# A change to a kernel

A Trainium2 kernel in raw Bass. Each change is traced through the code before it is run; then its result is given, and at the end why.

## The inputs

From the reference program:

~~~python
kernel_name = 'mk_vit_tower_d1_tok_img1024_r4_ebd50e'
~~~

The reference program's inputs, by name, type and shape:

~~~text
x: float32 [64, 3, 256, 256]
L0_tok_scharr: float32 [2, 1, 3, 3]
L0_attn_w: float32 [256]
L0_attn_u: float32 [256]
L0_attn_time_mix_k: float32 [1, 1, 256]
L0_attn_time_mix_v: float32 [1, 1, 256]
L0_attn_time_mix_r: float32 [1, 1, 256]
L0_attn_Wk: float32 [256, 256]
L0_attn_Wv: float32 [256, 256]
L0_attn_Wr: float32 [256, 256]
L0_attn_Wo: float32 [256, 256]
L0_ffn_Wg: float32 [8, 256]
L0_ffn_ln_scale: float32 [8, 256]
L0_ffn_ln_bias: float32 [8, 256]
L0_ffn_W1: float32 [8, 256, 64]
L0_ffn_b1: float32 [8, 64]
L0_ffn_W2: float32 [8, 64, 256]
L0_ffn_b2: float32 [8, 256]
~~~

## The kernel

This version passes the check below. Parts that the changes do not touch are left out, as marked.

~~~python
import concourse.bass as bass
from concourse import mybir
from contextlib import ExitStack
F32 = mybir.dt.float32
F32R = mybir.dt.float32r
BF16 = mybir.dt.bfloat16
ALU = mybir.AluOpType
ACT = mybir.ActivationFunctionType
AXIS_X = mybir.AxisListType.X
GRAY_WEIGHTS = (0.2989, 0.587, 0.114)
LN_EPS = 1e-5
NEVER = -1e38
BONUS_CAP = 40.0
MASK_OUT = -float(2 ** 40)
LOAD, GRAY, EDGE, WKV, PROJ, FFN = range(6)
UNROLL = 4
SETUP_PARAMS, SETUP_CONV = 7, 7
SETUP_PROJECTIONS, SETUP_EXPERTS, SETUP_ALL = 11, 20, 23
CLEARED_B2, CLEARED_IDENT, CLEARED_TAPS, CLEARED_MASK = 1, 3, 7, 17
class Step:
    def __init__(self, j, u, pairs):
        self.j, self.u, self.pairs = j, u, pairs
    def first(self):
        return isinstance(self.j, int) and UNROLL * self.j + self.u == 0
    def has(self, stage):
        return not isinstance(self.j, int) or 0 <= UNROLL * self.j + self.u - stage < self.pairs
    def buf(self, stage, n=2):
        return (self.u - stage) % n
    def count(self, stage, per_pair, k, back=0):
        v = self.j * (UNROLL * per_pair) + (per_pair * (self.u - stage - back) + k)
        return min(max(0, v), per_pair * self.pairs) if isinstance(v, int) else v
    def dma_count(self, stage, dmas, n=2, back=0):
        v = self.j * (UNROLL // n * 16 * dmas) + 16 * dmas * ((self.u - stage - back) // n + 1)
        return max(0, v) if isinstance(v, int) else v
def vision_layer(nc, x, scharr, w, u, time_mix_k, time_mix_v, time_mix_r, Wk, Wv, Wr, Wo,
                 Wg, ln_scale, ln_bias, W1, b1, W2, b2, out):
    B, NCOL, T, D = x.shape
    E, _, H = W1.shape
    P = 128
    PAIRS = B // 2
    HALF = T // P
    CH = D // P
    NB = HALF * 2
    NM = E * H // P
    assert T == 256 and D == 256 and NCOL == 3 and E == 8 and E * H == 512
    assert PAIRS % UNROLL == 0 and PAIRS // UNROLL >= 2
    ROW_W, ROW_U, ROW_TM = 0, 2, (4, 6, 8)
    ROW_SCALE, ROW_BIAS, ROW_B1 = 10, 10 + E * CH, 10 + 2 * E * CH
    ROWS = ROW_B1 + NM
    ROW_TILE = 32
    TILES = T // ROW_TILE
    PITCH = D + 2
    IMAGE = (T + 2) * PITCH
    TAPS = 3 * ROW_TILE + 6
    X_DMAS = 10
    x_planes = x.rearrange("n c h w -> (n c) h w")
    gray_dram = nc.dram_tensor("gray_dram", [2, 2, T + 2, PITCH], F32).ap()
    with ExitStack() as ctx:
        def sb(name, shape, dt=F32):
            return ctx.enter_context(nc.sbuf_tensor(name, shape, dt))
        def sem(name):
            return ctx.enter_context(nc.semaphore(name))
# ... lines 63 to 69 left out
        step_diff = sb("step_diff", [P, NB, T])
        mixed = [sb(f"mixed_{n}", [P, NB, T]) for n in "kvr"]
        gap = sb("gap", [P, NB, T])
        v_sb = sb("v_sb", [P, NB, T])
        gate = sb("gate", [P, NB, T])
        max_state = sb("max_state", [P, NB, T + 1])
        den_state = sb("den_state", [P, NB, T + 1])
        num_state = sb("num_state", [P, NB, T + 1])
        fresh = sb("fresh", [P, NB, T + 1])
        decay = sb("decay", [P, NB, T + 1])
        bonus = sb("bonus", [P, NB, T])
        den = sb("den", [P, NB, T])
        abs_a = sb("abs_a", [P, HALF, 2 * D])
        rwkv = sb("rwkv", [P, NB, T])
        resid = [sb(f"resid{i}", [P, NB, D]) for i in range(4)]
        normed2 = sb("normed2", [P, NB, D])
        normed2_t = sb("normed2_t", [P, CH, 2, T])
        route = sb("route", [P, NB, P], BF16)
        route_t = sb("route_t", [P, 2, T], BF16)
        hidden = sb("hidden", [P, NM, 2, T])
        stats = [sb(f"stats{i}", [P, NB, 6]) for i in range(2)]
        moments = [sb(f"moments{i}", [P, NB, 2]) for i in range(2)]
        log_var = [sb(f"log_var{i}", [P, NB]) for i in range(2)]
        rstd = [sb(f"rstd{i}", [P, NB]) for i in range(2)]
        neg_shift = sb("neg_shift", [P, NB])
        best = sb("best", [P, NB])
        rank = sb("rank", [P, NB, E])
        best_rank = sb("best_rank", [P, NB])
        ident = sb("ident", [P, P])
        ident_bf = sb("ident_bf", [P, P], BF16)
        taps = sb("taps", [P, 3, ROW_TILE])
        conv_w = sb("conv_w", [P, 2, ROW_TILE])
        params = sb("params", [P, ROWS])
        w_t = [sb(f"w_{n}_t", [P, CH, D]) for n in "kvro"]
        wg_t = sb("wg_t", [P, CH, ROW_TILE])
        logits_t = sb("logits_t", [P, P])
        w1_t = sb("w1_t", [P, CH, E * H])
        b1_full = sb("b1_full", [P, NM])
        w2_sb = sb("w2_sb", [P, NM, D])
        b2_parts = sb("b2_parts", [P, D], BF16)
        mask_rows = sb("mask_rows", [P, E * H], BF16)
        exp_w = sb("exp_w", [P, CH])
        neg_exp_w = sb("neg_exp_w", [P, CH])
        cap_less_u = sb("cap_less_u", [P, CH])
        cap = sb("cap", [P, 1])
        eps = sb("eps", [P, 2])
        descending = sb("descending", [P, E])
        scharr_dj = sb("scharr_dj", [P, 6])
        w_raw = [(gate, bonus)[i // 2][:, 2 * (i % 2):2 * (i % 2) + 2, :] for i in range(4)]
        wg_raw = edge[3][0:E, 0, :]
        params_raw = edge[3][0:ROWS, 1, 0:P]
        b2_raw = edge[3][:, 2, :]
        b2_rest = edge[3][:, 3, :]
        b2_mid = den_state[:, 0, 0:128].bitcast(BF16)
        w1_raw = hidden[:, 0:2, :, :].rearrange("p a b c -> p a (b c)")
        bank = [ctx.enter_context(nc.psum_tensor(f"bank{i}", [P, 512], F32)) for i in range(8)]
        BANK_EDGE, BANK_WO, BANK_K, BANK_V, BANK_R = (3, 5, 1, 2), (0, 1), (7, 1), (4, 1), (3, 2)
        BANK_HIDDEN, BANK_NORMED2, BANK_Y, BANK_NORMED = (4, 6, 7, 5), (4, 7), (3, 0), (7, 4)
        BANK_LOGITS_T, BANK_LOGITS, BANK_ROUTE, BANK_W = 6, 4, 5, (4, 6, 7, 0)
        logits = bank[BANK_LOGITS][:, 0:P].rearrange("p (b e) -> p b e", b=NB)[:, :, 0:E]
        route_ps = bank[BANK_ROUTE][:, 0:256].bitcast(BF16)
        params_ps, wg_ps, b1_ps = bank[0][:, 0:ROWS], bank[6][:, 0:CH * E], bank[6][:, 64:64 + NM * E]
        planes_in = [sem(f"planes_in{i}") for i in range(2)]
        s_params_in, s_scharr_dj_in, s_borders = sem("params_in"), sem("scharr_dj_in"), sem("borders")
        s_wo_in = sem("wo_in")
        s_w_in, s_wg_in, s_w1_in, s_w2_in = sem("w_in"), sem("wg_in"), sem("w1_in"), sem("w2_in")
        s_b2_in = sem("b2_in")
        s_cleared, s_built = sem("cleared"), sem("built")
        s_dve_setup, s_act_setup, s_pe_setup = sem("dve_setup"), sem("act_setup"), sem("pe_setup")
        gray_out = [sem(f"gray_out{i}") for i in range(2)]
        s_rows_loaded = sem("rows_loaded")
        stored = [sem(f"stored{i}") for i in range(4)]
        s_red_blue, s_gray = sem("red_blue"), sem("gray_done")
        s_edge_ps, s_abs, s_edge = sem("edge_ps"), sem("abs"), sem("edge_done")
        s_stats, s_moments, s_log_var, s_rstd = [[sem(f"{n}{i}") for i in range(2)] for n in (
            "stats", "moments", "log_var", "rstd")]
        s_shift, s_normed, s_normed_ps, s_normed_t = sem("shift"), sem("normed"), sem("normed_ps"), sem("normed_t")
        s_diff, s_mix_k, s_mix_v, s_mix_r = sem("diff"), sem("mix_k"), sem("mix_v"), sem("mix_r")
        s_k_ps, s_v_ps, s_r_ps, s_v, s_gate = sem("k_ps"), sem("v_ps"), sem("r_ps"), sem("v"), sem("gate")
        s_max, s_gap, s_fresh_arg, s_decay_arg, s_cap_arg, s_fresh, s_bonus = [sem(n) for n in (
            "max_done", "gap_done", "fresh_arg", "decay_arg", "cap_arg", "fresh_done", "bonus_done")]
        s_den_state, s_den, s_fresh_v, s_num_state = [sem(n) for n in (
            "den_state_done", "den_done", "fresh_v_done", "num_state_done")]
        s_log_den, s_recip, s_bonus_v, s_num, s_gated, s_rwkv = [sem(n) for n in (
            "log_den", "recip", "bonus_v", "num", "gated", "rwkv_done")]
        s_wo_ps, s_resid = sem("wo_ps"), sem("resid_done")
        s_normed2, s_normed2_ps, s_normed2_t = sem("normed2_done"), sem("normed2_ps"), sem("normed2_t_done")
        s_logits_ps, s_logits_t, s_logits = sem("logits_ps"), sem("logits_t_done"), sem("logits_done")
        s_best, s_hits, s_ranked, s_best_rank, s_route, s_route_ps, s_route_t = [sem(n) for n in (
            "best_done", "hits", "ranked", "best_rank_done", "route", "route_ps", "route_t")]
        s_hidden_ps, s_masked, s_hidden, s_y_ps, s_result = [sem(n) for n in (
            "hidden_ps", "masked", "hidden_done", "y_ps", "result_done")]
        def wait(eng, semaphore, value):
            if not isinstance(value, int) or value > 0:
                eng.wait_ge(semaphore, value)
        def run_steps(eng, step, setup_before={}):
            for i in range(UNROLL):
                if i in setup_before:
                    setup_before[i]()
                step(Step(0, i, PAIRS))
            for i in range(UNROLL):
                if UNROLL + i in setup_before:
                    setup_before[UNROLL + i]()
                step(Step(1, i, PAIRS))
            with eng.Fori(2, PAIRS // UNROLL) as j:
# ... lines 175 to 180 left out
        def _(sp):
            def load_planes(j, c, buf):
                for half in range(HALF):
                    first = j * (UNROLL * 6) + 6 * c
                    src = x_planes[bass.ds(first, 6), half * P:(half + 1) * P, :]
                    sp.dma_start(planes[buf][:, 2 * half:2 * half + 2, :, :].rearrange("p i c w -> p (i c) w"),
                                 src.rearrange("n p w -> p n w")).then_inc(planes_in[buf], 16)
# ... lines 188 to 207 left out
            def load_later_weights():
                for ct in range(CH):
                    sp.dma_start(w1_raw[:, ct, :].rearrange("p (e h) -> p e h", e=E),
                                 W1[:, ct * P:(ct + 1) * P, :].rearrange("e p h -> p e h")).then_inc(s_w1_in, 16)
                for i in range(3):
                    sp.dma_start(b2_raw[32 * i:32 * i + E, :], b2).then_inc(s_b2_in, 16)
                sp.dma_start(w_raw[3], Wo.rearrange("(a p) c -> p a c", p=P)).then_inc(s_wo_in, 16)
                sp.dma_start(wg_raw, Wg).then_inc(s_wg_in, 16)
                sp.dma_start(w2_sb[:, :, :], W2.rearrange("e h d -> (e h) d").rearrange("(m p) d -> p m d", p=P)
                             ).then_inc(s_w2_in, 16)
# ... lines 218 to 222 left out
            def step(at):
                if at.has(LOAD) and not at.first():
                    wait(sp, s_gray, at.count(LOAD, 1, 1, back=2))
                    load_planes(at.j, at.u, at.buf(LOAD))
                if at.has(GRAY):
                    b = at.buf(GRAY)
                    wait(sp, s_gray, at.count(GRAY, 1, 1))
                    for half in range(HALF):
                        if half == 1:
                            wait(sp, s_edge_ps, at.count(GRAY, 4, 4, back=1))
                        dst = gray_dram[b, :, 1 + half * P:1 + (half + 1) * P, :].rearrange("i p w -> p i w")
                        sp.dma_start(dst, gray[:, 2 * half:2 * half + 2, :]).then_inc(gray_out[b], 16)
# ... lines 235 to 247 left out
                if at.has(FFN):
                    b = at.buf(FFN, 4)
                    for half in range(HALF):
                        wait(sp, s_result, at.count(FFN, 2, half + 1))
                        first = at.j * (UNROLL * 2) + 2 * (at.u - FFN)
                        dst = out[bass.ds(first, 2), half * P:(half + 1) * P, :].rearrange("n p w -> p n w")
                        sp.dma_start(dst, resid[b][:, 2 * half:2 * half + 2, :]).then_inc(stored[b], 16)
            run_steps(sp, step, {2: load_later_weights})
            for i in range(4):
                sp.wait_ge(stored[i], 16 * HALF * PAIRS // 4)
        @block.gpsimd
        def _(pool):
# ... lines 260 to 278 left out
            pool.wait_ge(s_cleared, 8)
            for g in range(NM):
                rows = slice(32 * g, 32 * (g + 1))
                pool.affine_select(out=mask_rows[rows, :], in_=mask_rows[rows, :], compare_op=ALU.is_ge, fill=0.0,
# ... lines 283 to 305 left out
        def _(dve):
            own = [0]
            def done(ins):
                own[0] += 1
                ins.then_inc(s_dve_setup, 1)
                dve.wait_ge(s_dve_setup, own[0])
            dve.wait_ge(s_scharr_dj_in, 80)
            dve.wait_ge(s_cleared, CLEARED_TAPS)
            done(dve.tensor_scalar(scharr_dj[0:TAPS, :], scharr_dj[0:TAPS, :], 0.5 * GRAY_WEIGHTS[2], None, ALU.mult))
            done(dve.tensor_copy(ident_bf[:, :], ident[:, :]))
            for di in range(3):
                for c in range(2):
# ... lines 318 to 320 left out
                    else:
                        ins = dve.scalar_tensor_tensor(out=conv_w[0:TAPS, c, :], in0=taps[0:TAPS, di, :],
                                                       scalar=weight, in1=conv_w[0:TAPS, c, :],
                                                       op0=ALU.mult, op1=ALU.add)
                done(ins)
            dve.wait_ge(s_built, 1)
            done(dve.tensor_copy(best_rank[:, 0:1], cap[:, :]))
            dve.wait_ge(s_pe_setup, 1)
            done(dve.tensor_copy(params[:, :], params_ps))
            assert own[0] == SETUP_CONV
            def setup_projections():
                dve.tensor_scalar(cap_less_u[:, :], params[:, ROW_U:ROW_U + CH], -1.0, BONUS_CAP,
                                  ALU.mult, ALU.add)
                dve.wait_ge(s_act_setup, 1)
                done(dve.tensor_scalar(neg_exp_w[:, :], exp_w[:, :], -1.0, None, ALU.mult))
                dve.wait_ge(s_pe_setup, 2)
                for i in range(3):
                    scale_weights(i, 1.0)
                assert own[0] == SETUP_PROJECTIONS
            def setup_first():
                setup_projections()
                setup_experts()
            def scale_weights(i, scale):
                done(dve.tensor_scalar(w_t[i][:, :, :].rearrange("p a d -> p (a d)"), bank[BANK_W[i]][:, :],
                                       scale, None, ALU.mult))
            def setup_output_projection():
                dve.wait_ge(s_pe_setup, 3)
                scale_weights(3, 0.5)
                done(dve.tensor_copy(wg_t[:, :, 0:E], wg_ps.rearrange("p (c e) -> p c e", c=CH)))
                for m in range(NM):
                    for i in range(2):
                        rows = slice(64 * i, 64 * i + 64)
                        col = m * E + 2 * m + i
                        ins = dve.tensor_tensor(b1_full[rows, m:m + 1], b1_ps[rows, col:col + 1],
                                                params[rows, ROW_B1 + m:ROW_B1 + m + 1], ALU.add)
                done(ins)
                assert own[0] == SETUP_ALL
            def setup_experts():
                dve.wait_ge(s_w1_in, 32)
                for ct in range(CH):
                    cols = params[:, ROW_SCALE + ct:ROW_BIAS:CH]
                    done(dve.tensor_tensor(w1_t[:, ct, :].rearrange("p (e h) -> p e h", e=E),
                                           w1_raw[:, ct, :].rearrange("p (e h) -> p e h", e=E),
                                           cols.unsqueeze(2).to_broadcast([P, E, H]), ALU.mult))
                dve.wait_ge(s_b2_in, 48)
                b2_high = b2_parts[:, :]
                done(dve.tensor_copy(b2_mid, b2_raw))
                done(dve.tensor_tensor(b2_rest, b2_raw, b2_mid, ALU.subtract))
                done(dve.tensor_copy(b2_high[0:E, :], b2_mid[0:E, :]))
                done(dve.tensor_copy(b2_mid, b2_rest))
                done(dve.tensor_copy(b2_high[32:32 + E, :], b2_mid[32:32 + E, :]))
                done(dve.tensor_tensor(b2_rest, b2_rest, b2_mid, ALU.subtract))
                done(dve.tensor_copy(b2_high[64:64 + E, :], b2_rest[64:64 + E, :]))
                assert own[0] == SETUP_EXPERTS
            def gray_of(at):
                if not at.has(GRAY):
                    return
                b = at.buf(GRAY)
                wait(dve, planes_in[b], at.dma_count(GRAY, HALF))
                wait(dve, gray_out[1 - b], at.dma_count(GRAY, HALF, back=1))
                dve.scalar_tensor_tensor(out=gray[:, :, 1:D + 1], in0=planes[b][:, :, 0, :],
                                         scalar=GRAY_WEIGHTS[0] / GRAY_WEIGHTS[2], in1=planes[b][:, :, 2, :],
# ... lines 383 to 387 left out
            def edge_sum(half, at):
                if not at.has(EDGE):
                    return
                wait(dve, s_abs, at.count(EDGE, 4, 2 * half + 2))
                hh = edge[at.buf(EDGE, 4)][:, 2 * half:2 * half + 2, :].rearrange("p i w -> p (i w)")
                dve.tensor_tensor(hh, hh, abs_a[:, half, :], ALU.add).then_inc(s_edge, 1)
            def edge_stats(at):
                if not at.has(EDGE):
                    return
                wait(dve, s_edge, at.count(EDGE, 2, 2))
                for b in range(NB):
                    ins = dve.bn_stats(stats[0][:, b, :], edge[at.buf(EDGE, 4)][:, b, :])
                ins.then_inc(s_stats[0], 1)
            def resid_stats(at):
                if not at.has(PROJ):
                    return
                wait(dve, s_resid, at.count(PROJ, 2, 2))
                for b in range(NB):
                    ins = dve.bn_stats(stats[1][:, b, :], resid[at.buf(PROJ, 4)][:, b, :])
                ins.then_inc(s_stats[1], 1)
            def aggregate(i, stage, at):
                if not at.has(stage):
                    return
                for b in range(NB):
                    ins = dve.bn_aggr(moments[i][:, b, :], stats[i][:, b, :])
                ins.then_inc(s_moments[i], 1)
            def edge_shift(at):
                if not at.has(EDGE):
                    return
                wait(dve, s_rstd[0], at.count(EDGE, 1, 1))
                dve.scalar_tensor_tensor(out=neg_shift[:, :], in0=moments[0][:, :, 0], scalar=-1.0,
                                         in1=rstd[0][:, :], op0=ALU.mult, op1=ALU.mult).then_inc(s_shift, 1)
            def step_difference(at):
                if not at.has(EDGE):
                    return
                wait(dve, s_normed_t, at.count(EDGE, 2, 2))
                dve.tensor_tensor(step_diff[:, :, :], normed_t[:, :, 1:T + 1], normed_t[:, :, 0:T],
                                  ALU.subtract).then_inc(s_diff, 1)
            def mix(i, stage, mix_done, at):
                if not at.has(stage):
                    return
                if i == 0:
                    wait(dve, s_diff, at.count(stage, 1, 1))
                for ct in range(CH):
                    seg = slice(2 * ct, 2 * ct + 2)
                    ins = dve.scalar_tensor_tensor(
                        out=mixed[i][:, seg, :], in0=step_diff[:, seg, :],
                        scalar=params[:, ROW_TM[i] + ct:ROW_TM[i] + ct + 1],
                        in1=normed_t[:, seg, 0:T], op0=ALU.mult, op1=ALU.add)
                ins.then_inc(mix_done, 1)
            def running_max(ct, at):
                if not at.has(WKV):
                    return
                wait(dve, s_k_ps, at.count(WKV, 2, 1 + ct))
                for i in range(2):
                    ins = dve.tensor_tensor_scan(
                        max_state[:, 2 * ct + i, 1:T + 1], neg_exp_w[:, ct:ct + 1].to_broadcast([P, T]),
                        bank[BANK_K[ct]][:, i * T:(i + 1) * T], NEVER, ALU.add, ALU.max)
                ins.then_inc(s_max, 1)
            def gap_of(ct, at):
                if not at.has(WKV):
                    return
                wait(dve, s_max, at.count(WKV, 2, 1 + ct))
                dve.tensor_tensor(gap[:, 2 * ct:2 * ct + 2, :], pair_view(bank[BANK_K[ct]]),
                                  max_state[:, 2 * ct:2 * ct + 2, 0:T], ALU.subtract).then_inc(s_gap, 1)
            def den_scan(at):
                if not at.has(WKV):
                    return
                wait(dve, s_fresh, at.count(WKV, 1, 1))
                dve.tensor_tensor_scan(flat(den_state), flat(decay), flat(fresh), 0.0,
                                       ALU.mult, ALU.add).then_inc(s_den_state, 1)
            def fresh_values(at):
                if not at.has(WKV):
                    return
                wait(dve, s_v, at.count(WKV, 2, 2))
                wait(dve, s_den_state, at.count(WKV, 1, 1))
                dve.tensor_tensor(fresh[:, :, 1:T + 1], fresh[:, :, 1:T + 1], v_sb[:, :, :],
                                  ALU.mult).then_inc(s_fresh_v, 1)
            def denominator(at):
                if not at.has(WKV):
                    return
                wait(dve, s_bonus, at.count(WKV, 1, 1))
                dve.tensor_tensor(den[:, :, :], bonus[:, :, :], den_state[:, :, 0:T], ALU.add).then_inc(s_den, 1)
            def num_scan(at):
                if not at.has(WKV):
                    return
                wait(dve, s_fresh_v, at.count(WKV, 1, 1))
                dve.tensor_tensor_scan(flat(num_state), flat(decay), flat(fresh), 0.0,
                                       ALU.mult, ALU.add).then_inc(s_num_state, 1)
            def bonus_values(at):
                if not at.has(WKV):
                    return
                wait(dve, s_den, at.count(WKV, 1, 1))
                dve.tensor_tensor(bonus[:, :, :], bonus[:, :, :], v_sb[:, :, :], ALU.mult).then_inc(s_bonus_v, 1)
            def numerator(at):
                if not at.has(WKV):
                    return
                wait(dve, s_bonus_v, at.count(WKV, 1, 1))
                dve.tensor_tensor(bonus[:, :, :], bonus[:, :, :], num_state[:, :, 0:T], ALU.add).then_inc(s_num, 1)
            def gate_numerator(at):
                if not at.has(WKV):
                    return
                wait(dve, s_gate, at.count(WKV, 2, 2))
                wait(dve, s_num, at.count(WKV, 1, 1))
                dve.scalar_tensor_tensor(out=bonus[:, :, :], in0=gate[:, :, :], scalar=1.0, in1=bonus[:, :, :],
                                         op0=ALU.add, op1=ALU.mult).then_inc(s_gated, 1)
            def gated_wkv(at):
                if not at.has(PROJ):
                    return
                wait(dve, s_gated, at.count(PROJ, 1, 1))
                wait(dve, s_recip, at.count(PROJ, 1, 1))
                dve.tensor_tensor(rwkv[:, :, :], bonus[:, :, :], den[:, :, :], ALU.mult).then_inc(s_rwkv, 1)
            def residual(half, at):
                if not at.has(PROJ):
                    return
                b = at.buf(PROJ, 4)
                if half == 0:
                    wait(dve, stored[b], at.dma_count(PROJ, HALF, n=4, back=4))
                wait(dve, s_wo_ps, at.count(PROJ, 2, half + 1))
                dve.tensor_tensor(resid[b][:, 2 * half:2 * half + 2, :], pair_view(bank[BANK_WO[half]]),
                                  edge[b][:, 2 * half:2 * half + 2, :], ALU.add).then_inc(s_resid, 1)
            def normalise2(at):
                if not at.has(PROJ):
                    return
                wait(dve, s_rstd[1], at.count(PROJ, 1, 1))
                for b in range(NB):
                    ins = dve.tensor_scalar(normed2[:, b, :], resid[at.buf(PROJ, 4)][:, b, :],
                                            moments[1][:, b, 0:1], rstd[1][:, b:b + 1], ALU.subtract, ALU.mult)
                ins.then_inc(s_normed2, 1)
            def best_logit(at):
                if not at.has(PROJ):
                    return
                wait(dve, s_logits, at.count(PROJ, 1, 1))
                dve.tensor_reduce(best[:, :], logits, AXIS_X, ALU.max).then_inc(s_best, 1)
            def best_hits(at):
                if not at.has(FFN):
                    return
                wait(dve, s_best, at.count(FFN, 1, 1))
                dve.tensor_tensor(rank[:, :, :], logits, best[:, :].unsqueeze(2).to_broadcast([P, NB, E]),
                                  ALU.is_equal).then_inc(s_hits, 1)
            def rank_hits(at):
                if not at.has(FFN):
                    return
                wait(dve, s_hits, at.count(FFN, 1, 1))
                dve.tensor_tensor(rank[:, :, :], rank[:, :, :], descending[:, :].unsqueeze(1).to_broadcast([P, NB, E]),
                                  ALU.mult).then_inc(s_ranked, 1)
            def first_hit(at):
                if not at.has(FFN):
                    return
                wait(dve, s_ranked, at.count(FFN, 1, 1))
                dve.tensor_reduce(best_rank[:, :], rank[:, :, :], AXIS_X, ALU.max).then_inc(s_best_rank, 1)
            def route_of(at):
                if not at.has(FFN):
                    return
                wait(dve, s_best_rank, at.count(FFN, 1, 1))
                groups = route[:, :, :].rearrange("p b (g e) -> p b g e", g=4)
                dve.tensor_tensor(groups[:, :, :, 0:E], rank[:, :, :].unsqueeze(2).to_broadcast([P, NB, 4, E]),
                                  best_rank[:, :].unsqueeze(2).unsqueeze(3).to_broadcast([P, NB, 4, E]),
                                  ALU.is_equal).then_inc(s_route, 1)
            def result(half, at):
                if not at.has(FFN):
                    return
                total = resid[at.buf(FFN, 4)][:, 2 * half:2 * half + 2, :]
                wait(dve, s_y_ps, at.count(FFN, 2, half + 1))
                dve.tensor_tensor(total, pair_view(bank[BANK_Y[half]]), total, ALU.add).then_inc(s_result, 1)
            def step(at):
                mix(1, WKV, s_mix_v, at)
# ... lines 555 to 566 left out
                residual(1, at)
                resid_stats(at)
                if at.has(PROJ):
                    wait(dve, s_stats[1], at.count(PROJ, 1, 1))
                edge_sum(1, at)
                aggregate(1, PROJ, at)
                edge_stats(at)
                if at.has(EDGE):
                    wait(dve, s_stats[0], at.count(EDGE, 1, 1))
                mix(2, WKV, s_mix_r, at)
                aggregate(0, EDGE, at)
                den_scan(at)
                normalise2(at)
                fresh_values(at)
                edge_shift(at)
                denominator(at)
                num_scan(at)
                bonus_values(at)
                result(0, at)
                numerator(at)
                step_difference(at)
                gate_numerator(at)
                mix(0, EDGE, s_mix_k, at)
                result(1, at)
                best_logit(at)
            def flat(t):
                return t[:, :, :].rearrange("p s t -> p (s t)")
            def pair_view(ps):
                return ps[:, :].rearrange("p (i w) -> p i w", i=2)
            run_steps(dve, step, {2: setup_first, 3: setup_output_projection})
        @block.scalar
        def _(act):
            act.wait_ge(s_dve_setup, SETUP_PARAMS)
            act.activation(exp_w[:, :], params[:, ROW_W:ROW_W + CH], ACT.Exp).then_inc(s_act_setup, 1)
            def log_denominator(at):
                if not at.has(PROJ):
                    return
                wait(act, s_den, at.count(PROJ, 1, 1))
                act.activation(den[:, :, :], den[:, :, :], ACT.Ln).then_inc(s_log_den, 1)
            def reciprocal(at):
                if not at.has(PROJ):
                    return
                wait(act, s_log_den, at.count(PROJ, 1, 1))
                act.activation(den[:, :, :], den[:, :, :], ACT.Exp, scale=-1.0).then_inc(s_recip, 1)
            def absolute(n, at):
                if not at.has(EDGE):
                    return
                half, c = divmod(n, 2)
                total = edge[at.buf(EDGE, 4)][:, 2 * half:2 * half + 2, :].rearrange("p i w -> p (i w)")
                wait(act, s_edge_ps, at.count(EDGE, 4, n + 1))
                act.activation((abs_a[:, half, :], total)[c], bank[BANK_EDGE[n]][:, :], ACT.Abs).then_inc(s_abs, 1)
            def copy_v(ct, at):
                if not at.has(WKV):
                    return
                wait(act, s_v_ps, at.count(WKV, 2, 1 + ct))
                act.activation(v_sb[:, 2 * ct:2 * ct + 2, :], pair_view(bank[BANK_V[ct]]), ACT.Copy).then_inc(s_v, 1)
            def fresh_arg(at):
                if not at.has(WKV):
                    return
                for ct in range(CH):
                    seg = slice(2 * ct, 2 * ct + 2)
                    ins = act.activation(fresh[:, seg, 1:T + 1], gap[:, seg, :], ACT.Relu,
                                         bias=neg_exp_w[:, ct:ct + 1], scale=-1.0)
                ins.then_inc(s_fresh_arg, 1)
            def decay_arg(at):
                if not at.has(WKV):
                    return
                for ct in range(CH):
                    seg = slice(2 * ct, 2 * ct + 2)
                    wait(act, s_gap, at.count(WKV, 2, 1 + ct))
                    ins = act.activation(decay[:, seg, 1:T + 1], gap[:, seg, :], ACT.Relu, bias=exp_w[:, ct:ct + 1])
                ins.then_inc(s_decay_arg, 1)
            def decay_of(at):
                if not at.has(WKV):
                    return
                wait(act, s_decay_arg, at.count(WKV, 1, 1))
                act.activation(decay[:, :, 1:T + 1], decay[:, :, 1:T + 1], ACT.Exp, scale=-1.0)
            def fresh_of(at):
                if not at.has(WKV):
                    return
                wait(act, s_fresh_arg, at.count(WKV, 1, 1))
                act.activation(fresh[:, :, 1:T + 1], fresh[:, :, 1:T + 1], ACT.Exp, scale=-1.0).then_inc(s_fresh, 1)
            def bonus_arg(at):
                if not at.has(WKV):
                    return
                for ct in range(CH):
                    seg = slice(2 * ct, 2 * ct + 2)
                    ins = act.activation(bonus[:, seg, :], gap[:, seg, :], ACT.Relu,
                                         bias=cap_less_u[:, ct:ct + 1], scale=-1.0)
                ins.then_inc(s_cap_arg, 1)
            def bonus_of(at):
                if not at.has(WKV):
                    return
                wait(act, s_cap_arg, at.count(WKV, 1, 1))
                act.activation(bonus[:, :, :], bonus[:, :, :], ACT.Exp, bias=cap[:, :], scale=-1.0).then_inc(s_bonus, 1)
            def reciprocal_std(i, stage, at):
                if not at.has(stage):
                    return
                wait(act, s_moments[i], at.count(stage, 1, 1))
                act.activation(log_var[i][:, :], moments[i][:, :, 1], ACT.Ln, bias=eps[:, i:i + 1],
                               scale=1.0 if i == 0 else 1.0 + LN_EPS).then_inc(s_log_var[i], 1)
                wait(act, s_log_var[i], at.count(stage, 1, 1))
                act.activation(rstd[i][:, :], log_var[i][:, :], ACT.Exp, scale=-0.5).then_inc(s_rstd[i], 1)
            def copy_route(at):
                if not at.has(FFN):
                    return
                wait(act, s_route_ps, at.count(FFN, 1, 1))
                act.activation(route_t[:, :, :].rearrange("p i t -> p (i t)"), route_ps, ACT.Copy).then_inc(s_route_t, 1)
            def gelu(m, at):
                if not at.has(FFN):
                    return
                if m == 0:
                    wait(act, s_masked, at.count(FFN, 1, 1))
                wait(act, s_hidden_ps, at.count(FFN, 4, m + 1))
                act.activation(hidden[:, m, :, :], pair_view(bank[BANK_HIDDEN[m]]), ACT.Gelu,
                               bias=b1_full[:, m:m + 1]).then_inc(s_hidden, 1)
            def gate_of(ct, at):
                if not at.has(WKV):
                    return
                wait(act, s_r_ps, at.count(WKV, 2, 1 + ct))
                act.activation(gate[:, 2 * ct:2 * ct + 2, :], pair_view(bank[BANK_R[ct]]), ACT.Tanh, scale=0.5
                               ).then_inc(s_gate, 1)
            def normalise(at):
                if not at.has(EDGE):
                    return
                wait(act, s_shift, at.count(EDGE, 1, 1))
                for b in range(NB):
                    ins = act.activation(normed[:, b, :], edge[at.buf(EDGE, 4)][:, b, :], ACT.Identity,
                                         bias=neg_shift[:, b:b + 1], scale=rstd[0][:, b:b + 1])
                ins.then_inc(s_normed, 1)
            def copy_normed2(ct, at):
                if not at.has(PROJ):
                    return
                wait(act, s_normed2_ps, at.count(PROJ, 2, ct + 1))
                act.activation(normed2_t[:, ct, :, :], pair_view(bank[BANK_NORMED2[ct]]), ACT.Copy
                               ).then_inc(s_normed2_t, 1)
            def copy_normed(ct, at):
                if not at.has(EDGE):
                    return
                wait(act, s_normed_ps, at.count(EDGE, 2, ct + 1))
                act.activation(normed_t[:, 2 * ct:2 * ct + 2, 1:T + 1], pair_view(bank[BANK_NORMED[ct]]),
                               ACT.Copy).then_inc(s_normed_t, 1)
            def copy_logits(at):
                if not at.has(PROJ):
                    return
                wait(act, s_logits_ps, at.count(PROJ, 1, 1))
                act.activation(logits_t[:, :], bank[BANK_LOGITS_T][:, 0:P], ACT.Copy).then_inc(s_logits_t, 1)
            def step(at):
                if at.u == 0:
                    act.preload_act_table_set("natural_log_exp_and_others")
                log_denominator(at)
                reciprocal(at)
                absolute(0, at)
                absolute(1, at)
                absolute(2, at)
                copy_v(0, at)
                decay_arg(at)
                decay_of(at)
                absolute(3, at)
                fresh_arg(at)
                fresh_of(at)
                copy_route(at)
                bonus_arg(at)
                reciprocal_std(1, PROJ, at)
                bonus_of(at)
                copy_v(1, at)
                reciprocal_std(0, EDGE, at)
                for m in range(NM):
                    gelu(m, at)
                gate_of(0, at)
                normalise(at)
                copy_normed2(0, at)
                copy_normed2(1, at)
                copy_normed(0, at)
                copy_normed(1, at)
                gate_of(1, at)
                if at.has(WKV):
                    act.preload_act_table_set("natural_log_exp_and_others")
                copy_logits(at)
            def pair_view(ps):
                return ps[:, :].rearrange("p (i w) -> p i w", i=2)
            act.wait_ge(s_dve_setup, SETUP_CONV)
            run_steps(act, step, {3: lambda: act.wait_ge(s_dve_setup, SETUP_PROJECTIONS)})
        @block.tensor
        def _(pe):
            def transposed_weights(i):
                for ct in range(CH):
                    for dt in range(CH):
                        ins = pe.transpose(bank[BANK_W[i]][:, ct * D + dt * P:ct * D + (dt + 1) * P],
                                           w_raw[i][:, dt, ct * P:(ct + 1) * P], ident[:, :])
                return ins
# ... lines 758 to 765 left out
            def before_projections():
                pe.wait_ge(s_dve_setup, SETUP_PROJECTIONS)
                pe.wait_ge(s_wo_in, 16)
                transposed_weights(3)
# ... lines 770 to 772 left out
                pe.wait_ge(s_w1_in, 32)
                for m in range(NM):
                    for ct in range(CH):
                        ins = pe.matmul(b1_ps[:, m * E:(m + 1) * E], w1_raw[:, ct, m * P:(m + 1) * P],
                                        params[:, ROW_BIAS + ct:ROW_B1:CH], start=(ct == 0), stop=(ct == CH - 1))
                ins.then_inc(s_pe_setup, 1)
            def before_experts():
                pe.wait_ge(s_w2_in, 16)
                pe.wait_ge(s_cleared, CLEARED_MASK)
            def convolve(n, at):
                if not at.has(EDGE):
                    return
                half, c = divmod(n, 2)
                if n == 0:
                    wait(pe, s_rows_loaded, at.count(EDGE, 16 * X_DMAS, 16 * X_DMAS))
                    wait(pe, s_result, at.count(EDGE, 2, 1, back=4))
                for q in range(4):
                    rows = rows_in[0:TAPS, 4 * half + q, :, :].rearrange("p i w -> p (i w)")
                    ins = pe.matmul(bank[BANK_EDGE[n]][ROW_TILE * q:ROW_TILE * (q + 1), :],
                                    conv_w[0:TAPS, c, :], rows, start=True, stop=True)
                ins.then_inc(s_edge_ps, 1)
            def project(i, ct, ps, ps_done):
                for kt in range(CH):
                    ins = pe.matmul(ps[:, :], w_t[i][:, kt, ct * P:(ct + 1) * P],
                                    mixed[i][:, 2 * kt:2 * kt + 2, :].rearrange("p i t -> p (i t)"),
                                    start=(kt == 0), stop=(kt == CH - 1))
                ins.then_inc(ps_done, 1)
            def project_k(ct, at):
                if not at.has(WKV):
                    return
                if ct == 0:
                    wait(pe, s_mix_k, at.count(WKV, 1, 1))
                else:
                    wait(pe, s_abs, at.count(WKV, 4, 3, back=-1))
                project(0, ct, bank[BANK_K[ct]], s_k_ps)
            def project_v(ct, at):
                if not at.has(WKV):
                    return
                if ct == 0:
                    wait(pe, s_mix_v, at.count(WKV, 1, 1))
                    wait(pe, s_hits, at.count(WKV, 1, 1, back=2))
                else:
                    wait(pe, s_gap, at.count(WKV, 2, 2))
                    wait(pe, s_resid, at.count(WKV, 2, 2, back=1))
                project(1, ct, bank[BANK_V[ct]], s_v_ps)
            def project_r(ct, at):
                if not at.has(WKV):
                    return
                if ct == 0:
                    wait(pe, s_mix_r, at.count(WKV, 1, 1))
                else:
                    wait(pe, s_abs, at.count(WKV, 4, 4, back=-1))
                project(2, ct, bank[BANK_R[ct]], s_r_ps)
            def output_projection(half, at):
                if not at.has(PROJ):
# ... lines 828 to 830 left out
                else:
                    wait(pe, s_gap, at.count(PROJ, 2, 2, back=-1))
                for i in range(2):
                    for kt in range(CH):
                        ins = pe.matmul(bank[BANK_WO[half]][:, i * D:(i + 1) * D],
                                        rwkv[:, 2 * kt + i, half * P:(half + 1) * P], w_t[3][:, kt, :],
                                        start=(kt == 0), stop=(kt == CH - 1))
                ins.then_inc(s_wo_ps, 1)
            def transpose_route(at):
                if not at.has(FFN):
                    return
                wait(pe, s_route, at.count(FFN, 1, 1))
                for i in range(2):
                    for half in range(HALF):
                        col = i * T + half * P
                        ins = pe.transpose(route_ps[:, col:col + P], route[:, 2 * half + i, :], ident_bf[:, :])
                ins.then_inc(s_route_ps, 1)
            def first_layer(m, at):
                if not at.has(FFN):
                    return
                if m == 0:
                    wait(pe, s_v, at.count(FFN, 2, 1, back=-2))
                for kt in range(CH):
                    ins = pe.matmul(bank[BANK_HIDDEN[m]][:, :], w1_t[:, kt, m * P:(m + 1) * P],
                                    normed2_t[:, kt, :, :].rearrange("p i t -> p (i t)"),
                                    start=(kt == 0 and m < NM - 1), stop=(kt == CH - 1 and m == NM - 1))
                ins.then_inc(s_hidden_ps, 1)
            def mask_out(at):
                if not at.has(FFN):
                    return
                wait(pe, s_route_t, at.count(FFN, 1, 1))
                for m in range(NM):
                    rows = slice(32 * m, 32 * (m + 1))
                    ins = pe.matmul(bank[BANK_HIDDEN[m]][:, :], mask_rows[rows, m * P:(m + 1) * P],
                                    route_t[rows, :, :].rearrange("p i t -> p (i t)"),
                                    start=(m == NM - 1), stop=(m < NM - 1))
                ins.then_inc(s_masked, 1)
            def transposed(src, ps, ct):
                for i in range(2):
                    for half in range(HALF):
                        col = i * T + half * P
                        ins = pe.transpose(ps[:, col:col + P], src[:, 2 * half + i, ct * P:(ct + 1) * P], ident[:, :])
                return ins
            def transpose_normed2(ct, at):
                if not at.has(PROJ):
                    return
                if ct == 0:
                    wait(pe, s_hidden, at.count(PROJ, 4, 1, back=1))
                    wait(pe, s_normed2, at.count(PROJ, 1, 1))
                else:
                    wait(pe, s_hidden, at.count(PROJ, 4, 3, back=1))
                transposed(normed2, bank[BANK_NORMED2[ct]], ct).then_inc(s_normed2_ps, 1)
            def transpose_normed(ct, at):
                if not at.has(EDGE):
                    return
                if ct == 0:
                    wait(pe, s_normed2_t, at.count(EDGE, 2, 2, back=2))
                    wait(pe, s_normed, at.count(EDGE, 1, 1))
                transposed(normed, bank[BANK_NORMED[ct]], ct).then_inc(s_normed_ps, 1)
            def route_logits(at):
                if not at.has(PROJ):
                    return
                wait(pe, s_normed2_t, at.count(PROJ, 2, 2))
                for kt in range(CH):
                    for half in range(HALF):
                        for i in range(2):
                            q = 2 * half + i
                            ins = pe.matmul(bank[BANK_LOGITS_T][32 * q:32 * (q + 1), 0:P], wg_t[:, kt, :],
                                            normed2_t[:, kt, i, half * P:(half + 1) * P],
                                            start=(kt == 0), stop=(kt == CH - 1))
                ins.then_inc(s_logits_ps, 1)
            def transpose_logits(at):
                if not at.has(FFN):
                    return
                wait(pe, s_logits_t, at.count(FFN, 1, 1))
                pe.transpose(bank[BANK_LOGITS][:, 0:P], logits_t[:, :], ident[:, :]).then_inc(s_logits, 1)
            def second_layer(half, at):
                if not at.has(FFN):
                    return
                if half == 0:
                    wait(pe, s_gate, at.count(FFN, 2, 1, back=-2))
                    wait(pe, s_hidden, at.count(FFN, 4, 4))
                for i in range(2):
                    ps = bank[BANK_Y[half]][:, i * D:(i + 1) * D]
                    rows = slice(half * P, (half + 1) * P)
                    for m in range(NM):
                        pe.matmul(ps, hidden[:, m, i, rows], w2_sb[:, m, :], start=(m == 0), stop=False)
                    ins = pe.matmul(ps, route_t[:, i, rows], b2_parts[:, :], start=False, stop=True)
                ins.then_inc(s_y_ps, 1)
            def step(at):
                transpose_logits(at)
                convolve(0, at)
# ... lines 923 to 945 left out
                second_layer(1, at)
            run_steps(pe, step, {3: before_projections, 4: lambda: pe.wait_ge(s_dve_setup, SETUP_ALL),
                                 5: before_experts})
_INS = ['x', 'L0_tok_scharr', 'L0_attn_w', 'L0_attn_u', 'L0_attn_time_mix_k', 'L0_attn_time_mix_v',
        'L0_attn_time_mix_r', 'L0_attn_Wk', 'L0_attn_Wv', 'L0_attn_Wr', 'L0_attn_Wo', 'L0_ffn_Wg',
        'L0_ffn_ln_scale', 'L0_ffn_ln_bias', 'L0_ffn_W1', 'L0_ffn_b1', 'L0_ffn_W2', 'L0_ffn_b2']
_OUTS = [((64, 256, 256), 'float32')]
def kernel(**inputs):
# ... lines 954 to 959 left out
    for name in _INS:
        a = _np.ascontiguousarray(inputs[name])
        arrays[f"in_{name}_dram"] = a
        args.append(nc.dram_tensor(f"in_{name}_dram", a.shape, _mybir.dt.from_np(a.dtype), kind="ExternalInput").ap())
    for i, (shape, dtype) in enumerate(_OUTS):
        dt = _mybir.dt.from_np(_np.dtype(dtype))
        args.append(nc.dram_tensor(f"out_{i}_dram", shape, dt, kind="ExternalOutput").ap())
# ... lines 967 to 971 left out
~~~

## The check

Each version is built for the chip and then run in the instruction-level simulator with its race detector on. The run must end, and the outputs must be finite and agree with the reference within bounds. A version can fail by a data race, a semaphore race, a deadlock, NaN or inf, wrong values, a read of memory that it has not written, or a refusal by the build. The simulator fills memory that was never written with NaN and refuses most reads of bytes that still belong to an earlier tile. The race detector takes semaphore waits and drains, with what follows from them, as order. Queue order serves between TensorE's matmuls and transposes, except in the row-tile case below; on another engine it does not order a compute instruction's write after an earlier compute instruction's read, whatever the distance. It also counts as data races, when nothing orders them, two engines on one PSUM bank and 32-partition quadrant, reads included; two matmuls from different row tiles of one tiling mode into one bank and quadrant; and two Pool instructions in which different Q7 cores both read or both write the same 16 partitions, the cores being counted from each operand's start partition. A wait on an engine's compute instruction covers its earlier compute instructions. Most reads of SBUF or PSUM bytes last written under another tensor's name are refused, padding included.

## Change 1, to the kernel above

~~~diff
--- before.py
+++ after.py
@@ -15,7 +15,7 @@
 LOAD, GRAY, EDGE, WKV, PROJ, FFN = range(6)
 UNROLL = 4
 SETUP_PARAMS, SETUP_CONV = 7, 7
-SETUP_PROJECTIONS, SETUP_EXPERTS, SETUP_ALL = 11, 20, 23
+SETUP_PROJECTIONS, SETUP_EXPERTS, SETUP_ALL = 11, 22, 25
 CLEARED_B2, CLEARED_IDENT, CLEARED_TAPS, CLEARED_MASK = 1, 3, 7, 17
 class Step:
     def __init__(self, j, u, pairs):
@@ -84,6 +84,7 @@
         resid = [sb(f"resid{i}", [P, NB, D]) for i in range(4)]
         normed2 = sb("normed2", [P, NB, D])
         normed2_t = sb("normed2_t", [P, CH, 2, T])
+        normed2_hi, normed2_lo = [sb(f"normed2_{n}", [P, CH, 2, T], F32R) for n in ("hi", "lo")]
         route = sb("route", [P, NB, P], BF16)
         route_t = sb("route_t", [P, 2, T], BF16)
         hidden = sb("hidden", [P, NM, 2, T])
@@ -103,7 +104,7 @@
         w_t = [sb(f"w_{n}_t", [P, CH, D]) for n in "kvro"]
         wg_t = sb("wg_t", [P, CH, ROW_TILE])
         logits_t = sb("logits_t", [P, P])
-        w1_t = sb("w1_t", [P, CH, E * H])
+        w1_hi, w1_lo = [sb(f"w1_{n}", [P, CH, E * H], F32R) for n in ("hi", "lo")]
         b1_full = sb("b1_full", [P, NM])
         w2_sb = sb("w2_sb", [P, NM, D])
         b2_parts = sb("b2_parts", [P, D], BF16)
@@ -121,6 +122,7 @@
         b2_raw = edge[3][:, 2, :]
         b2_rest = edge[3][:, 3, :]
         b2_mid = den_state[:, 0, 0:128].bitcast(BF16)
+        w1_scaled = resid[0][:, :, :].rearrange("p (a b) d -> p a (b d)", a=CH)
         w1_raw = hidden[:, 0:2, :, :].rearrange("p a b c -> p a (b c)")
         bank = [ctx.enter_context(nc.psum_tensor(f"bank{i}", [P, 512], F32)) for i in range(8)]
         BANK_EDGE, BANK_WO, BANK_K, BANK_V, BANK_R = (3, 5, 1, 2), (0, 1), (7, 1), (4, 1), (3, 2)
@@ -154,6 +156,7 @@
             "log_den", "recip", "bonus_v", "num", "gated", "rwkv_done")]
         s_wo_ps, s_resid = sem("wo_ps"), sem("resid_done")
         s_normed2, s_normed2_ps, s_normed2_t = sem("normed2_done"), sem("normed2_ps"), sem("normed2_t_done")
+        s_normed2_lo = sem("normed2_lo_done")
         s_logits_ps, s_logits_t, s_logits = sem("logits_ps"), sem("logits_t_done"), sem("logits_done")
         s_best, s_hits, s_ranked, s_best_rank, s_route, s_route_ps, s_route_t = [sem(n) for n in (
             "best_done", "hits", "ranked", "best_rank_done", "route", "route_ps", "route_t")]
@@ -359,9 +362,11 @@
                 dve.wait_ge(s_w1_in, 32)
                 for ct in range(CH):
                     cols = params[:, ROW_SCALE + ct:ROW_BIAS:CH]
-                    done(dve.tensor_tensor(w1_t[:, ct, :].rearrange("p (e h) -> p e h", e=E),
+                    done(dve.tensor_tensor(w1_scaled[:, ct, :].rearrange("p (e h) -> p e h", e=E),
                                            w1_raw[:, ct, :].rearrange("p (e h) -> p e h", e=E),
                                            cols.unsqueeze(2).to_broadcast([P, E, H]), ALU.mult))
+                done(dve.tensor_copy(w1_hi[:, :, :], w1_scaled))
+                done(dve.tensor_tensor(w1_lo[:, :, :], w1_scaled, w1_hi[:, :, :].bitcast(F32), ALU.subtract))
                 dve.wait_ge(s_b2_in, 48)
                 b2_high = b2_parts[:, :]
                 done(dve.tensor_copy(b2_mid, b2_raw))
@@ -514,6 +519,12 @@
                     ins = dve.tensor_scalar(normed2[:, b, :], resid[at.buf(PROJ, 4)][:, b, :],
                                             moments[1][:, b, 0:1], rstd[1][:, b:b + 1], ALU.subtract, ALU.mult)
                 ins.then_inc(s_normed2, 1)
+            def normed2_low(ct, at):
+                if not at.has(PROJ):
+                    return
+                wait(dve, s_normed2_t, at.count(PROJ, 2, ct + 1))
+                dve.tensor_tensor(normed2_lo[:, ct, :, :], pair_view(bank[BANK_NORMED2[ct]]),
+                                  normed2_hi[:, ct, :, :].bitcast(F32), ALU.subtract).then_inc(s_normed2_lo, 1)
             def best_logit(at):
                 if not at.has(PROJ):
                     return
@@ -581,6 +592,8 @@
                 edge_shift(at)
                 denominator(at)
                 num_scan(at)
+                normed2_low(0, at)
+                normed2_low(1, at)
                 bonus_values(at)
                 result(0, at)
                 numerator(at)
@@ -697,9 +710,13 @@
             def copy_normed2(ct, at):
                 if not at.has(PROJ):
                     return
-                wait(act, s_normed2_ps, at.count(PROJ, 2, ct + 1))
                 act.activation(normed2_t[:, ct, :, :], pair_view(bank[BANK_NORMED2[ct]]), ACT.Copy
                                ).then_inc(s_normed2_t, 1)
+            def copy_normed2_high(ct, at):
+                if not at.has(PROJ):
+                    return
+                wait(act, s_normed2_ps, at.count(PROJ, 2, ct + 1))
+                act.activation(normed2_hi[:, ct, :, :], pair_view(bank[BANK_NORMED2[ct]]), ACT.Copy)
             def copy_normed(ct, at):
                 if not at.has(EDGE):
                     return
@@ -735,7 +752,9 @@
                     gelu(m, at)
                 gate_of(0, at)
                 normalise(at)
+                copy_normed2_high(0, at)
                 copy_normed2(0, at)
+                copy_normed2_high(1, at)
                 copy_normed2(1, at)
                 copy_normed(0, at)
                 copy_normed(1, at)
@@ -850,10 +869,13 @@
                     return
                 if m == 0:
                     wait(pe, s_v, at.count(FFN, 2, 1, back=-2))
+                    wait(pe, s_normed2_lo, at.count(FFN, 2, 2))
                 for kt in range(CH):
-                    ins = pe.matmul(bank[BANK_HIDDEN[m]][:, :], w1_t[:, kt, m * P:(m + 1) * P],
-                                    normed2_t[:, kt, :, :].rearrange("p i t -> p (i t)"),
-                                    start=(kt == 0 and m < NM - 1), stop=(kt == CH - 1 and m == NM - 1))
+                    for n, (weights, part) in enumerate(((w1_hi, normed2_hi), (w1_lo, normed2_hi), (w1_hi, normed2_lo))):
+                        ins = pe.matmul(bank[BANK_HIDDEN[m]][:, :], weights[:, kt, m * P:(m + 1) * P],
+                                        part[:, kt, :, :].rearrange("p i t -> p (i t)"),
+                                        start=(kt == 0 and n == 0 and m < NM - 1),
+                                        stop=(kt == CH - 1 and n == 2 and m == NM - 1))
                 ins.then_inc(s_hidden_ps, 1)
             def mask_out(at):
                 if not at.has(FFN):
@@ -885,6 +907,7 @@
                     return
                 if ct == 0:
                     wait(pe, s_normed2_t, at.count(EDGE, 2, 2, back=2))
+                    wait(pe, s_normed2_lo, at.count(EDGE, 2, 2, back=2))
                     wait(pe, s_normed, at.count(EDGE, 1, 1))
                 transposed(normed, bank[BANK_NORMED[ct]], ct).then_inc(s_normed_ps, 1)
             def route_logits(at):
@@ -902,6 +925,7 @@
             def transpose_logits(at):
                 if not at.has(FFN):
                     return
+                wait(pe, s_normed2_lo, at.count(FFN, 2, 1))
                 wait(pe, s_logits_t, at.count(FFN, 1, 1))
                 pe.transpose(bank[BANK_LOGITS][:, 0:P], logits_t[:, :], ident[:, :]).then_inc(s_logits, 1)
             def second_layer(half, at):
~~~

### Trace

1. Hunks in order.
   - Constants: `SETUP_PROJECTIONS, SETUP_EXPERTS, SETUP_ALL` go from 11, 20, 23 to 11, 22, 25.
   - New SBUF: `normed2_hi`, `normed2_lo` `[P, CH, 2, T]` F32R. `w1_t` gives way to `w1_hi`, `w1_lo`, F32R. `w1_scaled` is a view of `resid[0]`.
   - New semaphore `s_normed2_lo`.
   - `setup_experts`: the scaled W1 goes to `w1_scaled`, then two new `done` instructions.
   - New DVE `normed2_low(ct)`, reading banks 4 and 7, placed after `num_scan`.
   - ACT: `copy_normed2` loses its wait; `copy_normed2_high` takes it over, reads the same bank and runs just before.
   - PE: `first_layer` does three F32R products per kt and waits on `s_normed2_lo`. `transpose_normed` (ct 0) and `transpose_logits` gain waits on it.

2. Setup counts. After projections `own[0]` is 11. Two scalings give 13, copy and subtract 15, and seven b2 instructions 22, which equals `SETUP_EXPERTS`. `scale_weights(3)`, the wg copy and one `done(ins)` for b1 give 25, which equals `SETUP_ALL`. The asserts hold.

3. Does `w1_scaled` collide with `resid[0]`? The view is `p (a b) d -> p a (b d)` with a=2: `[P, 2, 512]`, the right size. `setup_first` runs before step 2. The first printed write of `resid[0]` is `residual` at step 4 (`buf(PROJ,4)` = 0). It is on DVE, after `done` has waited for every setup instruction. The SP store of it comes at FFN. No printed raw weight is staged in `resid`. The bytes keep one name, `resid0`. Closed.

4. RAW within setup: both scaling instructions are waited by `done` before `tensor_copy(w1_hi, w1_scaled)`, and that one is waited before the subtract reads `w1_hi`. PE reads `w1_hi` and `w1_lo` first at step 5, after `4: lambda: pe.wait_ge(s_dve_setup, SETUP_ALL)`. W1 staging in `hidden` is overwritten only by `gelu` at step 5, behind `s_hidden_ps`, hence behind that same wait. Ordered.

5. Space. Growth is 4096 x 2 for normed2 and 4096 net for W1, 12288 bytes per partition. The exact total needs the left-out lines 63 to 69. The printed tensors come to roughly 120 KB before the change; planes, gray, rows, edge and normed at the shapes their uses suggest add about 70 KB. That lands near 203 KB against about 208 KiB (213 KB), apparently inside, though not provable exactly.

6. Operand legality. `normed2_low` has one PSUM input and one SBUF input, output to SBUF, all from partition 0. The Trainium skill's PSUM page limits a VectorE instruction to one PSUM tensor input, and this has one. Each new matmul has both operands F32R, K=128, 512 output columns, one bank. The hi and lo tensors are written with dtype F32R by their producers and viewed as F32 only for the subtraction. Does the build take an F32R output on ACT and DVE? The skill does not say; nothing printed is against it.

7. Accumulation flags. For m=0: six products, start only at kt=0, n=0, and the mask matmul closes with `stop=(m < NM - 1)`. For m=3 the mask matmul starts and the last product (kt=1, n=2) stops. No second start falls in a group. The products hi·hi + lo·hi + hi·lo omit only lo·lo, which is small if the F32R write rounds. Values should hold.

8. RAW on `normed2_hi`. ACT high(ct) carries no increment, but `copy_normed2(ct)` follows it and increments `s_normed2_t`. DVE waits `count(PROJ, 2, ct + 1)`, and a wait on an engine's compute instruction covers its earlier compute instructions. PE `first_layer(0)` waits `s_normed2_lo` at `count(FFN, 2, 2)`; at step 5 (j=1, u=1) this is 8 + 2(1-5) + 2 = 2, pair 0's value. At j=2, u=0 it is 16 - 10 + 2 = 8: step 8 handles pair 3. Right.

9. The removed wait in `copy_normed2`. `copy_normed2_high(ct)` precedes each with `wait(act, s_normed2_ps, at.count(PROJ, 2, ct + 1))`, the same value, on the same engine. Both only read the bank. Closed by that line.

10. WAR in the next step. ACT rewrites `normed2_hi` after `s_normed2_ps`. Are last step's DVE reads over? The PE transpose waited `s_normed2` from `normalise2`, issued on DVE after last step's `normed2_low`; this covers them. Are PE's `first_layer` reads over? ACT passed `gelu(3)`, which waited `s_hidden_ps` count 4, before the high copy. DVE's rewrite of `normed2_lo` waits on `s_normed2_t`, behind the same gelus. Both ordered.

11. PSUM bank 4. DVE reads it in `normed2_low(0)` after `s_normed2_t` count 1, so both ACT reads of bank 4 are complete. ACT then touches bank 7, while DVE is on bank 4. Next PE writer of 4: `transpose_normed(1)`, which follows `transpose_normed(0)` with its wait `count(EDGE, 2, 2, back=2)`. At step 4 this is 8 - 8 + 2 = 2, both low reads of the same step. Without EDGE (the drain steps), the next writer is `transpose_logits`, waiting `count(FFN, 2, 1)`, the read of bank 4. It heads the PE step, ahead of `project_v(0)` and `first_layer(0)`.

12. PSUM bank 7. DVE's `normed2_low(1)` waits for `s_normed2_t` count 2, so ACT has left it. `transpose_normed(0)` waits for count 2 of lo before rewriting 7, and `copy_normed(0)` reads only after that. `project_k(0)` needs `s_mix_k`, further down the chain through `s_normed_t`. Where EDGE is inactive in the step, WKV is inactive in the following one, and the next writer is `first_layer(2)`, behind `first_layer(0)`'s full wait. No collision.

13. Deadlock? In one step DVE now stops before `bonus_values` until ACT `copy_normed2(1)`. ACT ahead of it needs `s_bonus` inputs, `s_moments`, `s_masked`, `s_hidden_ps`, `s_r_ps` and `s_shift`; the DVE sources (`gap_of`, `aggregate`, `mix(2)`, `edge_shift`) must come before. `aggregate`, `mix(2)`, `normalise2` and `edge_shift` are printed above `normed2_low`. `gap_of` and `route_of` are in left-out lines 555 to 566, but `den_scan` and the preceding chain already need gap. PE `transpose_normed2` needs `s_hidden` and `s_normed2`, both available. `second_layer(0)` needs `s_gate` count 1 and `s_hidden`, which ACT gives before the copies; no printed PE wait on `s_result`, `s_gated` or `s_num` of the same step stands before the transposes. The PE step order, lines 923 to 945, is left out.

14. Across steps: `best_logit` at the end of DVE step s waits `s_logits` made by PE at the start of s+1. That transpose now needs lo count 1 from step s, issued above `best_logit`. No cycle. At step 5 its value is 8 - 8 + 1 = 1. The one incrementer of `s_normed2_lo` is DVE, in order, with nothing clearing it.

15. Weighing. No fault is established. Remaining risks are the unseen PE order, the exact space total and the F32R outputs. The riskiest new access is DVE's read of banks 4 and 7 in `normed2_low`; it is closed by `wait(pe, s_normed2_lo, at.count(EDGE, 2, 2, back=2))` and, in the drain steps, by the wait in `transpose_logits` for bank 4 and by `first_layer(0)`'s full wait for bank 7. The forecast is a pass.

Verdict before the run: it passes the check (chance of passing: 86 in 100).

### Result

The version passed the check. It also gave the right result on a Trainium2 chip.

## Why change 1 passed

A near version failed with a data race:

~~~text
PsumBankConflict: PSUM bank conflict (core 0): DVE READ(bank4) and the earlier Activation READ(bank4) both use PSUM bank 4, partitions 0-31, and nothing orders them: the earlier instruction is Activation instruction #67 and engine DVE is only synchronized with Activation instructions through #65.
Prior Instruction I-1980 : ACT Activation out=[dt.float32@normed2_t_set:[[1024, 128], [1, 512]]] in=[dt.float32@bank4_set:[[512, 128], [1, 512]], 0, 1, 0] func=ActivationFunctionType.Copy  update:S[normed2_t_done]++1
[cut]
~~~

From that version to this one:

~~~diff
--- before.py
+++ after.py
@@ -157,5 +157,5 @@
         s_wo_ps, s_resid = sem("wo_ps"), sem("resid_done")
         s_normed2, s_normed2_ps, s_normed2_t = sem("normed2_done"), sem("normed2_ps"), sem("normed2_t_done")
-        s_normed2_hi, s_normed2_lo = sem("normed2_hi_done"), sem("normed2_lo_done")
+        s_normed2_lo = sem("normed2_lo_done")
         s_logits_ps, s_logits_t, s_logits = sem("logits_ps"), sem("logits_t_done"), sem("logits_done")
         s_best, s_hits, s_ranked, s_best_rank, s_route, s_route_ps, s_route_t = [sem(n) for n in (
@@ -523,5 +523,5 @@
                 if not at.has(PROJ):
                     return
-                wait(dve, s_normed2_hi, at.count(PROJ, 2, ct + 1))
+                wait(dve, s_normed2_t, at.count(PROJ, 2, ct + 1))
                 dve.tensor_tensor(normed2_lo[:, ct, :, :], pair_view(bank[BANK_NORMED2[ct]]),
                                   normed2_hi[:, ct, :, :].bitcast(F32), ALU.subtract).then_inc(s_normed2_lo, 1)
@@ -717,6 +717,5 @@
                     return
                 wait(act, s_normed2_ps, at.count(PROJ, 2, ct + 1))
-                act.activation(normed2_hi[:, ct, :, :], pair_view(bank[BANK_NORMED2[ct]]), ACT.Copy
-                               ).then_inc(s_normed2_hi, 1)
+                act.activation(normed2_hi[:, ct, :, :], pair_view(bank[BANK_NORMED2[ct]]), ACT.Copy)
             def copy_normed(ct, at):
                 if not at.has(EDGE):
@@ -755,6 +754,6 @@
                 normalise(at)
                 copy_normed2_high(0, at)
+                copy_normed2(0, at)
                 copy_normed2_high(1, at)
-                copy_normed2(0, at)
                 copy_normed2(1, at)
                 copy_normed(0, at)
@@ -927,4 +926,5 @@
                 if not at.has(FFN):
                     return
+                wait(pe, s_normed2_lo, at.count(FFN, 2, 1))
                 wait(pe, s_logits_t, at.count(FFN, 1, 1))
                 pe.transpose(bank[BANK_LOGITS][:, 0:P], logits_t[:, :], ident[:, :]).then_inc(s_logits, 1)
~~~

The likeliest place for a break is PSUM bank 4. ACT reads the transposed `normed2` there twice, in `copy_normed2_high(0)` and `copy_normed2(0)`, and DVE reads it once, in `normed2_low(0)`. The passing code holds DVE with `wait(dve, s_normed2_t, at.count(PROJ, 2, ct + 1))`. That increment sits on the second ACT read of the bank, and a wait on an engine's compute instruction covers its earlier compute instructions, so both ACT reads are over. The same holds for bank 7 with the second count.

The near version waited on `s_normed2_hi`, which the first read incremented. Its ACT order was high(0), high(1), copy(0), copy(1). The message names DVE READ(bank4) against ACT READ(bank4) by the instruction that writes `normed2_t` and updates `normed2_t_done`, #67, with DVE synchronized only through #65. Two places after high(0) in that order is copy(0), which fits #65 and #67.

Putting copy(0) directly after high(0) would not by itself order DVE behind it (not run). The wait on the last reader's semaphore does.

The rule is that two engines on one PSUM bank and 32-partition quadrant need an order, even if both only read. The check and the message state it, and the Trainium skill's PSUM page reports `PSUM_COLLISION` and mostly wrong data for colliding ScalarE and VectorE reads.

The trace in hindsight. The forecast was right. Step 11 decided it: DVE reads bank 4 "after `s_normed2_t` count 1, so both ACT reads of bank 4 are complete", and step 12 does the same for bank 7 with count 2. The recounts agree: 11, 22 and 25 for the setup, 12288 bytes of growth, lo counts 2 at step 5 and 8 at step 8, and 1 for `transpose_logits` at step 5.

Step 5 guessed about 70 KB for left-out buffers, and step 13 leaned on the left-out PE order and on the left-out DVE lines for `gap_of` and `route_of`. Step 6 left the F32R outputs on ACT and DVE open. The pass settles that the space fits, the build takes those outputs and nothing deadlocks. The chip run also gave the right result.

To carry over. When a change adds a reader of a PSUM bank on a second engine, check that its wait covers the first engine's last access to that bank before it, reads included, and not merely the instruction that produced its other operand.
